# A change to a kernel

A Trainium2 kernel in Tile for eight cores. Each change is traced through the code before it is run; then its result is given, and at the end why.

## The inputs

From the reference program:

~~~python
kernel_name = 'mk_pixart_seq_d1_seqx_r4_846424'
~~~

The reference program's inputs, by name, type and shape, before any split over the cores:

~~~text
x: bfloat16 [32, 256, 256]
cond_1024: bfloat16 [32, 256]
ctx_1024: bfloat16 [32, 256, 256]
L0_xcond_W_mod: bfloat16 [256, 1536]
L0_xcond_b_mod: bfloat16 [1536]
L0_xcond_W_qkv: bfloat16 [256, 768]
L0_xcond_b_qkv: bfloat16 [768]
L0_xcond_W_proj: bfloat16 [256, 256]
L0_xcond_b_proj: bfloat16 [256]
L0_xcond_W_qc: bfloat16 [256, 256]
L0_xcond_b_qc: bfloat16 [256]
L0_xcond_W_kvc: bfloat16 [256, 512]
L0_xcond_b_kvc: bfloat16 [512]
L0_xcond_W_cproj: bfloat16 [256, 256]
L0_xcond_b_cproj: bfloat16 [256]
L0_xcond_W_mlp1: bfloat16 [256, 1024]
L0_xcond_b_mlp1: bfloat16 [1024]
L0_xcond_W_mlp2: bfloat16 [1024, 256]
L0_xcond_b_mlp2: bfloat16 [256]
~~~

## The kernel

This version passes the check below. Lines that stand in the diff are not repeated here, as marked.

~~~python
import numpy as np
from concourse import bass, mybir
from concourse.kernels.custom_comms.mesh import tile_mesh_allgather_device
BF = mybir.dt.bfloat16
F32 = mybir.dt.float32
ACT = mybir.ActivationFunctionType
ALU = mybir.AluOpType
ET = mybir.EngineType
LN_EPS = 1e-6
NB = 4
EXP_SET = "natural_log_exp_and_others"
GELU_SET = "gelu_apprx_tanh_and_others"
P = "L0_xcond_"
def input_shard_spec():
    s = ("core_a", "core_b", "hbm")
    return {"x": (s, None, None), "ctx_1024": (s, None, None), "cond_1024": (s, None)}
class Kern:
    def __init__(self, tc, ins, outs):
        self.tc, self.nc, self.ins, self.out = tc, tc.nc, ins, outs[0]
    def w(self, name):
        return self.ins[P + name]
    def load_w(self, eng, name, cols=None):
        src = self.w(name)
        K, N = src.shape
        k = K // 128
        t = self.const.tile([128, k, N], BF, name="sb_" + name)
        eng.dma_start(out=t[:], in_=src.rearrange("(k p) n -> p k n", p=128))
        return t
    def setup(self):
# ... lines 30 to 114 stand in the diff
        ps = self.ps.tile([128, 512], F32, name="pmod", tag="ot")
# ... lines 116 to 126 stand in the diff
        nc = self.nc
# ... lines 128 to 161 stand in the diff
        st = wk.tile([128, 2, 6], F32, name="st", tag="st", bufs=6)
        mv = wk.tile([128, 2, 2], F32, name="mv", tag="mv", bufs=6)
        for t in range(2):
# ... lines 165 to 184 stand in the diff
        ps = self.ps.tile([128, 2, 256], BF, name="pT", tag="ot")
        for f in range(2):
            for t in range(2):
                nc.tensor.transpose(ps[:, f, t * 128:(t + 1) * 128], src[:, t, f * 128:(f + 1) * 128], self.ident[:])
        o = self.wk.tile([128, 2, 256], BF, name=name, tag=name, bufs=bufs)
        if mod is None:
            nc.vector.tensor_copy(out=o[:], in_=ps[:])
        else:
            m = self.mod[mod]
            for f in range(2):
# ... lines 195 to 213 stand in the diff
            for k in range(2):
                nc.tensor.matmul(ps[:, m * 256:(m + 1) * 256], lhsT=W[:, k, col0 + m * 128:col0 + (m + 1) * 128], rhs=src[:, k, :],
                                 start=k == 0, stop=k == 1)
        kz = self.wk.tile([128, 2, 512], BF, name="kz", tag="kz" + key[0], bufs=2 if key[0] == "s" else 4)
        for par in range(2):
            nc.vector.tensor_scalar(out=kz[:, par, :], in0=ps[:], scalar1=self.mask[:, par:par + 1], scalar2=None, op0=ALU.mult)
        self.kz[key] = kz
    def v_proj(self, key, src, W, col0):
        nc = self.nc
        ps = self.ps.tile([128, 2, 256], F32, name="pv", tag="ot")
        for t in range(2):
            for k in range(2):
                nc.tensor.matmul(ps[:, t, :], lhsT=src[:, k, t * 128:(t + 1) * 128], rhs=W[:, k, col0:col0 + 256],
                                 start=k == 0, stop=k == 1)
        nc.vector.tensor_copy(out=self.vx[key][:, :, :, 0:16], in_=ps[:].rearrange("p t (h d) -> p t h d", d=16))
    def head_id(self, i):
# ... lines 230 to 249 stand in the diff
        o = self.ps.tile([128, 2, 8, 17], F32, name="po", tag="ot")
        for i in range(8 * f, 8 * f + 8):
            _, par, j = self.head_id(i)
            hl = 2 * j + par
            pt = self.pt.pop((key, i))
            for t in range(2):
                for kb in range(2):
                    nc.tensor.matmul(o[:, t, hl, :], lhsT=pt[:, kb * 256 + t * 128:kb * 256 + t * 128 + 128],
                                     rhs=self.vx[key][:, kb, f * 8 + hl, :], start=kb == 0, stop=kb == 1)
        r = self.R[:, (0 if a == "s" else NB) + b, f]
# ... lines 260 to 268 stand in the diff
        W = self.Wpg[b] if a == "s" else self.Wcproj
        src = self.T["at" + a, b]
# ... lines 271 to 468 stand in the diff
    with tc.sbuf_pool(name="const", bufs=1) as const, tc.sbuf_pool(name="wk", bufs=2) as wk:
        K.const, K.wk = const, wk
        with tc.psum_pool(name="psc", bufs=5) as psc, tc.psum_pool(name="ps", bufs=3) as ps:
            K.psc, K.ps = psc, ps
            K.run()
        every = const.tile([128, 8, NB * 512], BF, name="every")
        tile_mesh_allgather_device(tc, every[:], K.y[:].rearrange("p b t h -> p (b t h)"), "R p f -> S p R f",
                                   replica_groups=[list(range(8))])
        ov = outs[0].rearrange("(r b) (t p) h -> p r b t h", r=8, p=128)
        for r in range(8):
            nc.sync.dma_start(out=ov[:, r], in_=every[:, r, :].rearrange("p (b t h) -> p b t h", b=NB, t=2))
~~~

## The check

Each version is built for the chip and then run in the instruction-level simulator with its race detector on. The run must end, and the outputs must be finite and agree with the reference within bounds. A version can fail by a data race, a semaphore race, a deadlock, NaN or inf, wrong values, a read of memory that it has not written, or a refusal by the build. The simulator fills memory that was never written with NaN and refuses most reads of bytes that still belong to an earlier tile. Tile gives a tile its slot at its first write; tiles of one tag take their slots in the order in which the code first writes them, while other ready work may be reordered; a deadlock over slots is found when the kernel is built.

## Change 1, to the kernel above

~~~diff
--- before.py
+++ after.py
@@ -30,85 +30,106 @@
         nc, tc, ins = self.nc, self.tc, self.ins
         c = self.const
         nc.scalar.preload_act_table_set(EXP_SET)
-        self.x = [c.tile([128, 2, 256], BF, name=f"x{b}") for b in range(NB)]
-        self.ctx = [c.tile([128, 2, 256], BF, name=f"c{b}") for b in range(NB)]
-        def ldx(eng, t, src, b):
-            eng.dma_start(out=t[b][:], in_=src[b].rearrange("(t p) h -> p t h", p=128))
-        ldx(nc.sync, self.x, ins["x"], 0)
-        cT = c.tile([128, 2, NB], BF, name="cT")
-        for k in range(2):
-            nc.scalar.dma_start(out=cT[:, k, :], in_=ins["cond_1024"][:, k * 128:(k + 1) * 128].rearrange("b p -> p b"))
-        wmod = self.w("W_mod")
-        self.Wmod = c.tile([128, 2, 1536], BF, name="Wmod")
-        nc.sync.dma_start(out=self.Wmod[:, :, 0:512], in_=wmod[:, 0:512].rearrange("(k p) n -> p k n", p=128))
-        rows = c.tile([128, 128], BF, name="brows")
-        nc.gpsimd.memset(rows[:], 0.0)
-        off = 0
-        self.bcol = {}
-        for n, lo, hi in (("b_mod", 0, 1536), ("b_qkv", 0, 256), ("b_qkv", 512, 768), ("b_qc", 0, 256),
-                          ("b_kvc", 256, 512), ("b_mlp1", 0, 1024)):
-            nb = (hi - lo) // 128
-            nc.scalar.dma_start(out=rows[off:off + nb, :], in_=self.w(n)[lo:hi].rearrange("(r c) -> r c", c=128))
-            self.bcol[(n, lo)] = off
-            off += nb
-        nc.sync.dma_start(out=(t := c.tile([128, 2, 768], BF, name="Wqkv"))[:],
-                          in_=self.w("W_qkv").rearrange("(k p) n -> p k n", p=128))
-        self.Wqkv = t
-        ldx(nc.sync, self.ctx, ins["ctx_1024"], 0)
-        for b in range(1, NB):
-            ldx(nc.sync, self.x, ins["x"], b)
-        nc.sync.dma_start(out=self.Wmod[:, :, 512:1536], in_=wmod[:, 512:1536].rearrange("(k p) n -> p k n", p=128))
-        self.Wproj = self.load_w(nc.sync, "W_proj")
-        self.Wkvc = self.load_w(nc.sync, "W_kvc")
-        self.Wqc = self.load_w(nc.sync, "W_qc")
-        for b in range(1, NB):
-            ldx(nc.sync, self.ctx, ins["ctx_1024"], b)
-        bc = {}
-        for n, lo in (("b_proj", 0), ("b_cproj", 0), ("b_mlp2", 0), ("b_mod", 512), ("b_mod", 1280)):
-            t = c.tile([128, 256], BF, name=f"bc_{n}{lo}")
-            nc.gpsimd.dma_start(out=t[:], in_=self.w(n)[lo:lo + 256].partition_broadcast(128))
-            bc[(n, lo)] = t
-        self.bc = bc
-        self.Wcproj = self.load_w(nc.sync, "W_cproj")
-        self.W1 = self.load_w(nc.sync, "W_mlp1")
-        self.W2 = self.load_w(nc.sync, "W_mlp2")
-        idf = c.tile([128, 128], BF, name="ident")
-        nc.vector.memset(idf[:], 1.0)
-        nc.gpsimd.affine_select(out=idf[:], in_=idf[:], pattern=[[-1, 128]], compare_op=ALU.is_equal, fill=0.0, base=0,
-                                channel_multiplier=1)
-        self.ident = idf
+        self.ident = c.tile([128, 128], BF, name="ident")
+        nc.gpsimd.memset(self.ident[:], 1.0)
+        nc.gpsimd.affine_select(out=self.ident[:], in_=self.ident[:], pattern=[[-1, 128]], compare_op=ALU.is_equal, fill=0.0,
+                                base=0, channel_multiplier=1)
+        self.warm = c.tile([128, 512], BF, name="warm")
+        nc.vector.memset(self.warm[:], 0.0)
+        self.mhalf = c.tile([128, 2], F32, name="mhalf")
+        nc.vector.memset(self.mhalf[:], -0.5)
+        self.ones = c.tile([1, 256], BF, name="ones")
+        nc.vector.memset(self.ones[:], 1.0)
         mk = c.tile([128, 4, 2, 16], BF, name="mk_src")
         nc.vector.memset(mk[:], 0.0)
         nc.vector.memset(mk[:, :, 0, :], 1.0)
-        prod = c.tile([128, 128], F32, name="mk_prod")
-        nc.vector.tensor_tensor(out=prod[:], in0=idf[:], in1=mk[:].rearrange("p a b c -> p (a b c)"), op=ALU.mult)
-        self.mask = c.tile([128, 2], F32, name="mask")
-        nc.vector.reduce_sum(out=self.mask[:, 0:1], in_=prod[:], axis=mybir.AxisListType.X)
-        nc.vector.tensor_scalar(out=self.mask[:, 1:2], in0=self.mask[:, 0:1], scalar1=-1.0, scalar2=1.0, op0=ALU.mult, op1=ALU.add)
-        self.epsc = c.tile([128, 1], F32, name="epsc")
-        nc.vector.memset(self.epsc[:], LN_EPS)
-        e = c.tile([128, 2, NB], F32, name="sl_e")
-        nc.scalar.activation(out=e[:], in_=cT[:], func=ACT.Exp, scale=-1.0)
-        nc.vector.tensor_scalar(out=e[:], in0=e[:], scalar1=1.0, scalar2=None, op0=ALU.add)
-        nc.vector.reciprocal(out=e[:], in_=e[:])
-        self.scT = c.tile([128, 2, NB], BF, name="scT")
-        nc.vector.tensor_tensor(out=self.scT[:], in0=cT[:], in1=e[:], op=ALU.mult)
+        self.mk = mk
+        x, ctx, wmod = ins["x"], ins["ctx_1024"], self.w("W_mod")
+        x0 = c.tile([128, 1, 2, 256], BF, name="x0")
+        xr = c.tile([128, NB - 1, 2, 256], BF, name="xr")
+        c0 = c.tile([128, 1, 2, 256], BF, name="c0")
+        cr = c.tile([128, NB - 1, 2, 256], BF, name="cr")
+        self.x = [x0[:, 0]] + [xr[:, b] for b in range(NB - 1)]
+        self.ctx = [c0[:, 0]] + [cr[:, b] for b in range(NB - 1)]
+        def tok(src, lo, hi):
+            return src[lo:hi].rearrange("b (t p) h -> p b t h", p=128)
+        nc.sync.dma_start(out=x0[:], in_=tok(x, 0, 1))
+        self.cond = c.tile([2 * NB, 128], BF, name="cond")
+        nc.scalar.dma_start(out=self.cond[:], in_=ins["cond_1024"].rearrange("b (k c) -> (b k) c", c=128))
+        self.Wmod = c.tile([128, 2, 1536], BF, name="Wmod")
+        nc.sync.dma_start(out=self.Wmod[:, :, 0:512], in_=wmod[:, 0:512].rearrange("(k p) n -> p k n", p=128))
+        self.rowsA = c.tile([12, 128], BF, name="rowsA")
+        nc.scalar.dma_start(out=self.rowsA[:], in_=self.w("b_mod").rearrange("(r c) -> r c", c=128))
+        self.Wqkv = self.load_w(nc.sync, "W_qkv")
+        self.brow = {}
+        def row(eng, n, lo, hi):
+            t = c.tile([1, hi - lo], BF, name=f"row_{n}{lo}")
+            eng.dma_start(out=t[:], in_=self.w(n)[lo:hi].unsqueeze(0))
+            self.brow[n, lo] = t
+        row(nc.scalar, "b_qkv", 0, 256)
+        nc.sync.dma_start(out=xr[:], in_=tok(x, 1, NB))
+        nc.sync.dma_start(out=self.Wmod[:, :, 512:1536], in_=wmod[:, 512:1536].rearrange("(k p) n -> p k n", p=128))
+        self.rowsB = c.tile([12, 128], BF, name="rowsB")
+        row(nc.sync, "b_mod", 512, 768)
+        row(nc.sync, "b_proj", 0, 256)
+        nc.sync.dma_start(out=self.rowsB[0:2, :], in_=self.w("b_qkv")[512:768].rearrange("(r c) -> r c", c=128))
+        nc.sync.dma_start(out=self.rowsB[2:4, :], in_=self.w("b_kvc")[256:512].rearrange("(r c) -> r c", c=128))
+        nc.sync.dma_start(out=self.rowsB[4:12, :], in_=self.w("b_mlp1").rearrange("(r c) -> r c", c=128))
+        self.Wproj = self.load_w(nc.sync, "W_proj")
+        row(nc.sync, "b_qc", 0, 256)
+        self.Wqc = self.load_w(nc.sync, "W_qc")
+        nc.sync.dma_start(out=c0[:], in_=tok(ctx, 0, 1))
+        self.Wkvc = self.load_w(nc.sync, "W_kvc")
+        self.Wcproj = self.load_w(nc.sync, "W_cproj")
+        row(nc.sync, "b_cproj", 0, 256)
+        nc.sync.dma_start(out=cr[:], in_=tok(ctx, 1, NB))
+        row(nc.sync, "b_mod", 1280, 1536)
+        row(nc.sync, "b_mlp2", 0, 256)
+        self.W1 = self.load_w(nc.sync, "W_mlp1")
+        self.W2 = self.load_w(nc.sync, "W_mlp2")
         self.vx = {}
-        for a in ("s", "c"):
-            for b in range(NB):
+        for b in range(NB):
+            for a in ("s", "c"):
                 t = c.tile([128, 2, 16, 17], BF, name=f"vx{a}{b}")
                 nc.gpsimd.memset(t[:, :, :, 16:17], 1.0)
                 self.vx[a, b] = t
         self.R = c.tile([128, 2 * NB, 2, 2, 8], F32, name="Rall")
-        self.bT = c.tile([128, 40], F32, name="bT")
-        self.bTb = c.tile([128, 40], BF, name="bTb")
-        self.rows, self.nrows = rows, off
+    def masks(self):
+        nc, c = self.nc, self.const
+        prod = c.tile([128, 128], F32, name="mk_prod")
+        nc.vector.tensor_tensor(out=prod[:], in0=self.ident[:], in1=self.mk[:].rearrange("p a b c -> p (a b c)"), op=ALU.mult)
+        self.mask = c.tile([128, 2], F32, name="mask")
+        nc.vector.reduce_sum(out=self.mask[:, 0:1], in_=prod[:], axis=mybir.AxisListType.X)
+        nc.vector.tensor_scalar(out=self.mask[:, 1:2], in0=self.mask[:, 0:1], scalar1=-1.0, scalar2=1.0, op0=ALU.mult, op1=ALU.add)
+        self.sel = c.tile([NB, NB, 128], BF, name="sel")
+        nc.vector.tensor_copy(out=self.sel[:], in_=self.ident[0:NB, 0:NB].unsqueeze(2).to_broadcast([NB, NB, 128]))
+    def warm_up(self, n):
+        ps = self.ps.tile([128, 512], F32, name="pw", tag="ot")
+        for _ in range(n):
+            self.nc.tensor.matmul(ps[:], lhsT=self.warm[:, 0:128], rhs=self.warm[:], start=True, stop=True)
+    def silu(self):
+        nc, c = self.nc, self.const
+        e = c.tile([2 * NB, 128], F32, name="sl_e")
+        nc.scalar.activation(out=e[:], in_=self.cond[:], func=ACT.Exp, scale=-1.0)
+        nc.vector.tensor_scalar(out=e[:], in0=e[:], scalar1=1.0, scalar2=None, op0=ALU.add)
+        nc.vector.reciprocal(out=e[:], in_=e[:])
+        s = c.tile([2 * NB, 128], BF, name="sl_s")
+        nc.vector.tensor_tensor(out=s[:], in0=self.cond[:], in1=e[:], op=ALU.mult)
+        ps = self.ps.tile([128, 2, 256], BF, name="psl", tag="ot")
+        nc.tensor.transpose(ps[:, 0, 0:2 * NB], s[:], self.ident[0:2 * NB, 0:2 * NB])
+        nc.tensor.transpose(ps[:, 0, 16:28], self.rowsA[:], self.ident[0:12, 0:12])
+        self.scT = c.tile([128, NB, 2], BF, name="scT")
+        nc.vector.tensor_copy(out=self.scT[:], in_=ps[:, 0, 0:2 * NB].rearrange("p (b k) -> p b k", k=2))
+        self.bA = c.tile([128, 12], F32, name="bA")
+        nc.vector.tensor_copy(out=self.bA[:], in_=ps[:, 0, 16:28])
     def bias_T(self):
-        nc = self.nc
+        nc, c = self.nc, self.const
         ps = self.ps.tile([128, 2, 256], BF, name="pbT", tag="ot")
-        nc.tensor.transpose(ps[:, 0, 0:128], self.rows[:], self.ident[:])
-        nc.vector.tensor_copy(out=self.bT[:, 0:self.nrows], in_=ps[:, 0, 0:self.nrows])
-        nc.vector.tensor_copy(out=self.bTb[:, 0:self.nrows], in_=ps[:, 0, 0:self.nrows])
+        nc.tensor.transpose(ps[:, 0, 0:12], self.rowsB[:], self.ident[0:12, 0:12])
+        self.b1 = c.tile([128, 8], F32, name="b1")
+        self.bv = c.tile([128, 4], BF, name="bv")
+        nc.vector.tensor_copy(out=self.bv[:], in_=ps[:, 0, 0:4])
+        nc.vector.tensor_copy(out=self.b1[:], in_=ps[:, 0, 4:12])
     def mod_cols(self, which):
         nc, c = self.nc, self.const
         base = 0 if which == 0 else 768
@@ -116,11 +137,11 @@
         for i in range(4):
             for k in range(2):
                 nc.tensor.matmul(ps[:, i * NB:(i + 1) * NB], lhsT=self.Wmod[:, k, base + i * 128: base + (i + 1) * 128],
-                                 rhs=self.scT[:, k, :], start=k == 0, stop=k == 1)
+                                 rhs=self.scT[:, :, k], start=k == 0, stop=k == 1)
         t = c.tile([128, 4, NB], F32, name=f"mod{which}")
-        o = self.bcol["b_mod", 0] + base // 128
+        o = base // 128
         nc.vector.tensor_tensor(out=t[:], in0=ps[:, 0:4 * NB].rearrange("p (i b) -> p i b", b=NB),
-                                in1=self.bT[:, o:o + 4].unsqueeze(2).to_broadcast([128, 4, NB]), op=ALU.add)
+                                in1=self.bA[:, o:o + 4].unsqueeze(2).to_broadcast([128, 4, NB]), op=ALU.add)
         nc.vector.tensor_scalar(out=t[:, 2:4, :], in0=t[:, 2:4, :], scalar1=1.0, scalar2=None, op0=ALU.add)
         self.mod[which] = t
     def gate_bc(self, which, b):
@@ -128,34 +149,36 @@
         lo = 512 if which == 0 else 1280
         ps = self.ps.tile([128, 512], F32, name="pg", tag="ot")
         for k in range(2):
-            nc.tensor.matmul(ps[:, 0:256], lhsT=self.scT[:, k, b:b + 1].to_broadcast([128, 128]), rhs=self.Wmod[:, k, lo:lo + 256],
-                             start=k == 0, stop=k == 1)
-        t = self.const.tile([128, 256], BF if which == 0 else F32, name=f"gate{which}_{b}")
-        nc.vector.tensor_tensor(out=t[:], in0=ps[:, 0:256], in1=self.bc["b_mod", lo][:], op=ALU.add)
-        self.gate[which, b] = t
+            nc.tensor.matmul(ps[:, 0:256], lhsT=self.scT[:, b, k:k + 1].to_broadcast([128, 128]), rhs=self.Wmod[:, k, lo:lo + 256],
+                             start=k == 0, stop=False)
+        nc.tensor.matmul(ps[:, 0:256], lhsT=self.ones[:, 0:128], rhs=self.brow["b_mod", lo][:], start=False, stop=True)
         if which == 0:
             wg = self.const.tile([128, 2, 256], BF, name=f"Wpg{b}")
-            nc.vector.tensor_tensor(out=wg[:], in0=self.Wproj[:], in1=t[:].unsqueeze(1).to_broadcast([128, 2, 256]), op=ALU.mult)
+            nc.vector.tensor_tensor(out=wg[:], in0=self.Wproj[:], in1=ps[:, 0:256].unsqueeze(1).to_broadcast([128, 2, 256]), op=ALU.mult)
             self.Wpg[b] = wg
-            ba = self.const.tile([128, 256], F32, name=f"ba{b}")
-            nc.gpsimd.tensor_tensor(out=ba[:], in0=self.beff["s"][:], in1=t[:], op=ALU.mult)
-            xb = self.const.tile([128, 2, 256], F32, name=f"xb{b}")
-            nc.gpsimd.tensor_tensor(out=xb[:], in0=self.x[b][:], in1=ba[:].unsqueeze(1).to_broadcast([128, 2, 256]), op=ALU.add)
-            self.xb[b] = xb
         else:
-            bm = self.const.tile([128, 256], F32, name=f"bm{b}")
-            nc.gpsimd.tensor_tensor(out=bm[:], in0=self.bc["b_mlp2", 0][:], in1=t[:], op=ALU.mult)
-            self.bm[b] = bm
+            t = self.const.tile([128, 256], F32, name=f"gate{b}")
+            nc.vector.tensor_copy(out=t[:], in_=ps[:, 0:256])
+            self.gate[b] = t
     def beff_row(self, a):
-        nc = self.nc
-        col = self.bcol[("b_qkv", 512) if a == "s" else ("b_kvc", 256)]
-        W = self.Wproj if a == "s" else self.Wcproj
+        nc, c = self.nc, self.const
+        W, n, col = (self.Wproj, NB, 0) if a == "s" else (self.Wcproj, 1, 2)
         ps = self.ps.tile([128, 512], F32, name="pbe", tag="ot")
         for k in range(2):
-            nc.tensor.matmul(ps[:, 0:256], lhsT=self.bTb[:, col + k:col + k + 1].to_broadcast([128, 128]), rhs=W[:, k, :],
-                             start=k == 0, stop=k == 1)
-        t = self.const.tile([128, 256], F32, name=f"beff{a}")
-        nc.vector.tensor_tensor(out=t[:], in0=ps[:, 0:256], in1=self.bc["b_proj" if a == "s" else "b_cproj", 0][:], op=ALU.add)
+            nc.tensor.matmul(ps[0:n, 0:256], lhsT=self.bv[:, col + k:col + k + 1].to_broadcast([128, n]), rhs=W[:, k, :],
+                             start=k == 0, stop=False)
+        nc.tensor.matmul(ps[0:n, 0:256], lhsT=self.ones[:, 0:n], rhs=self.brow["b_proj" if a == "s" else "b_cproj", 0][:],
+                         start=False, stop=True)
+        t = c.tile([n, 256], BF, name=f"beff{a}")
+        if a == "s":
+            for k in range(2):
+                nc.tensor.matmul(ps[0:n, 256:512], lhsT=self.scT[:, :, k], rhs=self.Wmod[:, k, 512:768], start=k == 0, stop=False)
+            nc.tensor.matmul(ps[0:n, 256:512], lhsT=self.ones[:, 0:n], rhs=self.brow["b_mod", 512][:], start=False, stop=True)
+            g = c.tile([n, 256], F32, name="gate0")
+            nc.vector.tensor_copy(out=g[:], in_=ps[0:n, 256:512])
+            nc.vector.tensor_tensor(out=t[:], in0=ps[0:n, 0:256], in1=g[:], op=ALU.mult)
+        else:
+            nc.vector.tensor_copy(out=t[:], in_=ps[0:n, 0:256])
         self.beff[a] = t
     def ln_stats(self, src, key):
         nc, wk = self.nc, self.wk
@@ -165,20 +188,18 @@
             nc.vector.bn_stats(out=st[:, t, :], in_=src[:, t, :])
         for t in range(2):
             nc.vector.bn_aggr(out=mv[:, t, :], in_=st[:, t, :])
-        nm = wk.tile([128, 2], F32, name="nm", tag="nm", bufs=6)
-        nc.vector.tensor_scalar(out=nm[:], in0=mv[:, :, 0], scalar1=-1.0, scalar2=None, op0=ALU.mult)
-        self.lnst[key] = (mv, nm)
+        self.lnst[key] = mv
     def ln_apply(self, src, key, eng=None):
         nc, wk = self.nc, self.wk
-        mv, nm = self.lnst[key]
+        mv = self.lnst[key]
         rs = wk.tile([128, 2], F32, name="rs", tag="rs", bufs=6)
-        nc.scalar.activation(out=rs[:], in_=mv[:, :, 1], func=ACT.Ln, bias=self.epsc[:])
-        nc.scalar.activation(out=rs[:], in_=rs[:], func=ACT.Exp, scale=-0.5)
-        xn = wk.tile([128, 2, 256], BF, name="xn", tag="xn", bufs=4)
+        nc.gpsimd.tensor_scalar(out=rs[:], in0=mv[:, :, 1], scalar1=LN_EPS, scalar2=None, op0=ALU.add)
+        nc.gpsimd.tensor_tensor(out=rs[:], in0=rs[:], in1=self.mhalf[:], op=ALU.pow)
+        xn = wk.tile([128, 2, 256], BF, name="xn", tag="xn", bufs=6)
         eng = eng or nc.gpsimd
         for t in range(2):
-            eng.tensor_scalar(out=xn[:, t, :], in0=src[:, t, :], scalar1=nm[:, t:t + 1], scalar2=rs[:, t:t + 1],
-                              op0=ALU.add, op1=ALU.mult)
+            eng.tensor_scalar(out=xn[:, t, :], in0=src[:, t, :], scalar1=mv[:, t, 0:1], scalar2=rs[:, t:t + 1],
+                              op0=ALU.subtract, op1=ALU.mult)
         self.xn[key] = xn
     def transpose_to(self, key, src, name, mod=None, b=None, bufs=3):
         nc = self.nc
@@ -195,19 +216,18 @@
                 nc.vector.tensor_scalar(out=o[:, f, :], in0=ps[:, f, :], scalar1=m[:, 2 + f, b:b + 1], scalar2=m[:, f, b:b + 1],
                                         op0=ALU.mult, op1=ALU.add)
         self.T[key] = o
-    def q_proj(self, key, src, W, col0, bcol):
+    def q_proj(self, key, src, W, col0, brow):
         nc = self.nc
         ps = self.ps.tile([128, 512], F32, name="pq", tag="ot")
         for m in range(2):
             for k in range(2):
                 nc.tensor.matmul(ps[:, m * 256:(m + 1) * 256], lhsT=W[:, k, col0 + m * 128:col0 + (m + 1) * 128], rhs=src[:, k, :],
-                                 start=k == 0, stop=k == 1)
+                                 start=k == 0, stop=False)
+            nc.tensor.matmul(ps[:, m * 256:(m + 1) * 256], lhsT=brow[:, m * 128:(m + 1) * 128], rhs=self.ones[:], start=False, stop=True)
         q = self.wk.tile([128, 2, 256], BF, name="qT", tag="qT", bufs=3)
-        for m in range(2):
-            nc.vector.tensor_scalar(out=q[:, m, :], in0=ps[:, m * 256:(m + 1) * 256], scalar1=self.bT[:, bcol + m:bcol + m + 1],
-                                    scalar2=None, op0=ALU.add)
+        nc.vector.tensor_copy(out=q[:], in_=ps[:].rearrange("p (f n) -> p f n", f=2))
         self.q[key] = q
-    def k_proj(self, key, src, W, col0, fast=False):
+    def k_proj(self, key, src, W, col0):
         nc = self.nc
         ps = self.ps.tile([128, 512], F32, name="pk", tag="ot")
         for m in range(2):
@@ -230,20 +250,27 @@
         f, r = divmod(i, 8)
         par, j = divmod(r, 4)
         return f, par, j
-    def scores(self, key, heads):
+    def scores(self, key, i0, widths):
         nc = self.nc
         q, kz = self.q[key], self.kz[key]
-        pss = {i: self.psc.tile([128, 512], F32, name="sc", tag="sc") for i in heads}
+        tiles, where, i = [], {}, i0
+        for w in widths:
+            ps = self.psc.tile([128, w, 512], F32, name="sc", tag=f"sc{w}", bufs=2 if w == 2 else 1)
+            tiles.append((ps, i, w))
+            for n in range(w):
+                where[i] = ps[:, n]
+                i += 1
         for kb in range(2):
-            for i in heads:
+            for i in where:
                 f, par, j = self.head_id(i)
-                nc.tensor.matmul(pss[i][:, kb * 256:(kb + 1) * 256],
+                nc.tensor.matmul(where[i][:, kb * 256:(kb + 1) * 256],
                                  lhsT=kz[32 * j:32 * j + 32, par, f * 256 + kb * 128:f * 256 + kb * 128 + 128],
                                  rhs=q[32 * j:32 * j + 32, f, :], start=True, stop=True)
-        for i in heads:
-            pt = self.wk.tile([128, 512], BF, name="pt", tag="pt", bufs=20)
-            nc.scalar.activation(out=pt[:], in_=pss[i][:], func=ACT.Exp, scale=0.25)
-            self.pt[key, i] = pt
+        for ps, i, w in tiles:
+            pt = self.wk.tile([128, w, 512], BF, name="pt", tag=f"pt{w}", bufs=10 if w == 2 else 8)
+            nc.scalar.activation(out=pt[:], in_=ps[:], func=ACT.Exp, scale=0.25)
+            for n in range(w):
+                self.pt[key, i + n] = pt[:, n]
     def av(self, key, f):
         nc = self.nc
         a, b = key
@@ -260,9 +287,8 @@
         nc.vector.reciprocal(out=r, in_=o[:, :, :, 16])
         if f == 0:
             self.at[key] = self.wk.tile([128, 2, 256], BF, name="at", tag="at", bufs=3)
-        for t in range(2):
-            nc.vector.tensor_tensor(out=self.at[key][:, t, f * 128:(f + 1) * 128].rearrange("p (h d) -> p h d", d=16),
-                                    in0=o[:, t, :, 0:16], in1=r[:, t, :].unsqueeze(2).to_broadcast([128, 8, 16]), op=ALU.mult)
+        nc.vector.tensor_tensor(out=self.at[key][:, :, f * 128:(f + 1) * 128].rearrange("p t (h d) -> p t h d", d=16),
+                                in0=o[:, :, :, 0:16], in1=r.unsqueeze(3).to_broadcast([128, 2, 8, 16]), op=ALU.mult)
     def proj(self, key, nm):
         nc = self.nc
         a, b = key
@@ -271,198 +297,208 @@
         ps = self.ps.tile([128, 2, 256], F32, name="pp", tag="ot")
         for t in range(2):
             for k in range(2):
-                nc.tensor.matmul(ps[:, t, :], lhsT=src[:, k, t * 128:(t + 1) * 128], rhs=W[:, k, :], start=k == 0, stop=k == 1)
-        res = self.xb[b] if a == "s" else self.x1p[b]
-        o = self.wk.tile([128, 2, 256], F32, name=nm, tag=nm, bufs=2)
-        nc.vector.tensor_tensor(out=o[:], in0=ps[:], in1=res[:], op=ALU.add)
+                nc.tensor.matmul(ps[:, t, :], lhsT=src[:, k, t * 128:(t + 1) * 128], rhs=W[:, k, :], start=k == 0, stop=False)
+            bl = self.sel[:, b, :] if a == "s" else self.ones[:, 0:128]
+            nc.tensor.matmul(ps[:, t, :], lhsT=bl, rhs=self.beff[a][:], start=False, stop=True)
+        res = self.x[b] if a == "s" else self.x1[b][:]
+        o = self.wk.tile([128, 2, 256], F32, name=nm, tag=nm, bufs=4)
+        nc.vector.tensor_tensor(out=o[:], in0=ps[:], in1=res, op=ALU.add)
+        (self.x1 if a == "s" else self.x2)[b] = o
         self.ln_stats(o, (nm, b))
-        o2 = self.wk.tile([128, 2, 256], F32, name=nm + "p", tag=nm + "p", bufs=4)
-        add = self.beff["c"] if a == "s" else self.bm[b]
-        if a == "s":
-            self.x1[b], self.x1p[b] = o, o2
-        else:
-            self.x2[b], self.x2p[b] = o, o2
-        return lambda: nc.gpsimd.tensor_tensor(out=o2[:], in0=o[:], in1=add[:].unsqueeze(1).to_broadcast([128, 2, 256]), op=ALU.add)
-    def mlp1(self, bs, m):
+        self.ln_apply(o, (nm, b), nc.vector if key == ("c", NB - 1) else None)
+    def mlp1(self, bs, g):
         nc = self.nc
         n = len(bs)
-        ps = self.ps.tile([128, 512], F32, name="ph", tag="ot")
-        for k in range(2):
-            for i, b in enumerate(bs):
-                nc.tensor.matmul(ps[:, i * 256:(i + 1) * 256], lhsT=self.W1[:, k, m * 128:(m + 1) * 128], rhs=self.T["x2", b][:, k, :],
-                                 start=k == 0 and i == 0, stop=k == 1, skip_group_check=True)
-        if m == 0:
+        w = 4 // n
+        if g == 0:
             for b in bs:
                 self.h[b] = self.wk.tile([128, 8, 256], BF, name="hT", tag="hT", bufs=3)
-        c = self.bcol["b_mlp1", 0] + m
-        for i, b in enumerate(bs):
-            nc.scalar.activation(out=self.h[b][:, m, :], in_=ps[:, i * 256:(i + 1) * 256], func=ACT.Gelu_apprx_tanh, bias=self.bT[:, c:c + 1])
+        ps = self.psc.tile([128, 2, 512], F32, name="ph", tag="sc2", bufs=2)
+        pv = ps[:].rearrange("p a b -> p (a b)").rearrange("p (m i c) -> p m i c", m=w, i=n)
+        for mi in range(w):
+            m = g * w + mi
+            for i, b in enumerate(bs):
+                for k in range(2):
+                    nc.tensor.matmul(pv[:, mi, i, :], lhsT=self.W1[:, k, m * 128:(m + 1) * 128], rhs=self.T["x2", b][:, k, :],
+                                     start=k == 0, stop=k == 1)
+                nc.scalar.activation(out=self.h[b][:, m, :], in_=pv[:, mi, i, :], func=ACT.Gelu_apprx_tanh, bias=self.b1[:, m:m + 1])
     def mlp2(self, b):
         nc = self.nc
         ps = self.ps.tile([128, 2, 256], F32, name="py", tag="ot")
         for t in range(2):
             for k in range(8):
-                nc.tensor.matmul(ps[:, t, :], lhsT=self.h[b][:, k, t * 128:(t + 1) * 128], rhs=self.W2[:, k, :], start=k == 0, stop=k == 7)
+                nc.tensor.matmul(ps[:, t, :], lhsT=self.h[b][:, k, t * 128:(t + 1) * 128], rhs=self.W2[:, k, :], start=k == 0, stop=False)
+            nc.tensor.matmul(ps[:, t, :], lhsT=self.ones[:, 0:128], rhs=self.brow["b_mlp2", 0][:], start=False, stop=True)
         y = self.wk.tile([128, 2, 256], F32, name="y0", tag="y0", bufs=2)
-        nc.vector.tensor_tensor(out=y[:], in0=ps[:], in1=self.gate[1, b][:].unsqueeze(1).to_broadcast([128, 2, 256]), op=ALU.mult)
-        nc.vector.tensor_tensor(out=self.y[:, b, :, :], in0=y[:], in1=self.x2p[b][:], op=ALU.add)
+        nc.vector.tensor_tensor(out=y[:], in0=ps[:], in1=self.gate[b][:].unsqueeze(1).to_broadcast([128, 2, 256]), op=ALU.mult)
+        nc.vector.tensor_tensor(out=self.y[:, b, :, :], in0=y[:], in1=self.x2[b][:], op=ALU.add)
     def run(self):
         tc, nc = self.tc, self.nc
-        for n in "mod gate Wpg xb bm beff lnst xn T q kz pt at x1 x1p x2 x2p h".split():
+        for n in "mod gate Wpg beff lnst xn T q kz pt at x1 x2 h".split():
             setattr(self, n, {})
         self.y = self.const.tile([128, NB, 2, 256], BF, name="yout")
-        self.setup()
-        PEC = 0.513
         tasks = []
-        def T(name, cost, deps, emit, prio, bank=0.9):
-            tasks.append(dict(name=name, cost=cost, deps=deps, emit=emit, prio=prio, bank=bank))
-        LNL, TL = 2300, 1500
-        T("bT", 200, [], self.bias_T, -20)
-        T("mod0", 600, [("bT", 400)], lambda: self.mod_cols(0), -19)
+        def T(name, stages, deps, emit, prio, bank=True):
+            tasks.append(dict(name=name, stages=stages, deps=deps, emit=emit, prio=prio, bank=bank))
+        C = 0.47
         order = [("s", 0), ("s", 1), ("s", 2), ("c", 0), ("s", 3), ("c", 1), ("c", 2), ("c", 3)]
         start = {k: i * 16 for i, k in enumerate(order)}
+        load = dict(cond=2400, x0=2400, xr=5500, wmod=3700, wqkv=5000, wmodr=7000, rowsB=8000, wproj=8500, wqc=9000, c0=9500,
+                    wkvc=10000, wcproj=10500, cr=11000, w1=12500, w2=13500)
+        T("mask", [("DVE", 600)], [], self.masks, -40, False)
+        T("warm", [("PE", 3500)], [], lambda: self.warm_up(8), -39)
+        T("silu", [("ACT", 100), ("DVE", 600), ("PE", 100), ("DVE", 200)], ["cond"], self.silu, -30)
+        T("bT", [("PE", 100), ("DVE", 200)], ["rowsB"], self.bias_T, 0)
+        T("mod0", [("PE", 600), ("DVE", 250)], ["silu", "wmod"], lambda: self.mod_cols(0), -28)
+        LN, AP = 820, 1250
         for b in range(NB):
             pr = start["s", b] - 20
             def lnx(b=b):
                 self.ln_stats(self.x[b], ("x", b))
                 self.ln_apply(self.x[b], ("x", b), nc.vector if b == 0 else None)
-            T(f"lnx{b}", 0, [], lnx, pr, None)
-            T(f"xT{b}", 270, [(f"lnx{b}", LNL), ("mod0", 500)], lambda b=b: self.transpose_to(("x", b), self.xn["x", b], "xT", 0, b), pr)
-            T(f"qs{b}", 525, [(f"xT{b}", 1200)], lambda b=b: self.q_proj(("s", b), self.T["x", b], self.Wqkv, 0, self.bcol["b_qkv", 0]), pr)
-            T(f"ks{b}", 525, [(f"xT{b}", 1200)], lambda b=b: self.k_proj(("s", b), self.T["x", b], self.Wqkv, 256), pr)
-            T(f"vs{b}", 525, [(f"xT{b}", 1200)], lambda b=b: self.v_proj(("s", b), self.T["x", b], self.Wqkv, 512), pr + 10)
-        T("beffs", 270, [("bT", 400)], lambda: self.beff_row("s"), 2)
-        T("beffc", 270, [("bT", 400)], lambda: self.beff_row("c"), 6)
-        T("mod1", 600, [("bT", 400)], lambda: self.mod_cols(1), 30)
+            T(f"lnx{b}", [("DVE", LN), ("POOL", 150), ("DVE", 520)] if b == 0 else [("DVE", LN), ("POOL", AP)], ["x0" if b == 0 else "xr"], lnx,
+              pr - (12 if b == 0 else 6), False)
+            T(f"xT{b}", [("PE", 512 * C), ("DVE", 640)], [f"lnx{b}", "mod0"], lambda b=b: self.transpose_to(("x", b), self.xn["x", b], "xT", 0, b), pr)
+            T(f"qs{b}", [("PE", 1536 * C), ("DVE", 600)], [f"xT{b}", "wqkv"],
+              lambda b=b: self.q_proj(("s", b), self.T["x", b], self.Wqkv, 0, self.brow["b_qkv", 0]), pr)
+            T(f"ks{b}", [("PE", 1024 * C), ("DVE", 1316)], [f"xT{b}", "wqkv"], lambda b=b: self.k_proj(("s", b), self.T["x", b], self.Wqkv, 256), pr)
+            T(f"vs{b}", [("PE", 1024 * C), ("DVE", 600)], [f"xT{b}", "wqkv"], lambda b=b: self.v_proj(("s", b), self.T["x", b], self.Wqkv, 512), pr + 8)
+        T("beffs", [("PE", 1500 * C), ("DVE", 700)], ["bT", "wproj", "wmodr", "silu"], lambda: self.beff_row("s"), 2)
+        T("beffc", [("PE", 768 * C), ("DVE", 340)], ["bT", "wcproj"], lambda: self.beff_row("c"), 30)
+        T("mod1", [("PE", 600), ("DVE", 250)], ["silu", "wmodr"], lambda: self.mod_cols(1), 50)
         for b in range(NB):
-            T(f"g0{b}", 270, [("beffs", 700)], lambda b=b: self.gate_bc(0, b), start["s", b] + 4)
-            T(f"g1{b}", 270, [], lambda b=b: self.gate_bc(1, b), start["c", b] - 2)
-            pr = start["c", b] - 18
+            T(f"g0{b}", [("PE", 768 * C), ("DVE", 610)], ["silu", "wmodr", "wproj"], lambda b=b: self.gate_bc(0, b), start["s", b] + 6)
+            T(f"g1{b}", [("PE", 768 * C), ("DVE", 340)], ["silu", "wmodr"], lambda b=b: self.gate_bc(1, b), start["c", b] + 8)
+            pr = start["c", b] - 14
             def lnc(b=b):
                 self.ln_stats(self.ctx[b], ("k", b))
                 self.ln_apply(self.ctx[b], ("k", b))
-            T(f"lnc{b}", 0, [], lnc, pr, None)
-            T(f"cT{b}", 270, [(f"lnc{b}", LNL)], lambda b=b: self.transpose_to(("k", b), self.xn["k", b], "cT"), pr)
-            T(f"kc{b}", 525, [(f"cT{b}", 1100)], lambda b=b: self.k_proj(("c", b), self.T["k", b], self.Wkvc, 0), pr)
-            T(f"vc{b}", 525, [(f"cT{b}", 1100)], lambda b=b: self.v_proj(("c", b), self.T["k", b], self.Wkvc, 256), pr + 4)
-        later = {}
+            T(f"lnc{b}", [("DVE", LN), ("POOL", AP)], ["c0" if b == 0 else "cr", f"HEAD{max(start['c', b] - 30, 0)}"], lnc, pr - 6, False)
+            T(f"cT{b}", [("PE", 512 * C), ("DVE", 600)], [f"lnc{b}"], lambda b=b: self.transpose_to(("k", b), self.xn["k", b], "cT"), pr)
+            T(f"kc{b}", [("PE", 1024 * C), ("DVE", 1316)], [f"cT{b}", "wkvc"], lambda b=b: self.k_proj(("c", b), self.T["k", b], self.Wkvc, 0), pr)
+            T(f"vc{b}", [("PE", 1024 * C), ("DVE", 600)], [f"cT{b}", "wkvc"], lambda b=b: self.v_proj(("c", b), self.T["k", b], self.Wkvc, 256), pr + 4)
         for a in "sc":
             for b in range(NB):
+                last = (a, b) == ("c", NB - 1)
                 pr = start[a, b] + (6 if a == "s" else 10)
+                if last:
+                    pr = 60
                 for f in range(2):
-                    T(f"av{a}{b}{f}", 850, [(f"E{a}{b}{f * 8 + 7}", 250)] + ([(f"v{a}{b}", 900)]),
-                      lambda a=a, b=b, f=f: self.av((a, b), f), pr)
-                T(f"aT{a}{b}", 270, [(f"av{a}{b}1", 1700)], lambda a=a, b=b: self.transpose_to(("at" + a, b), self.at[a, b], "aT"), pr)
+                    T(f"av{a}{b}{f}", [("PE", 700), ("DVE", 450)], [f"E{a}{b}{f * 8 + 7}", f"v{a}{b}"], lambda a=a, b=b, f=f: self.av((a, b), f), pr)
+                T(f"aT{a}{b}", [("PE", 512 * C), ("DVE", 600)], [f"av{a}{b}1"], lambda a=a, b=b: self.transpose_to(("at" + a, b), self.at[a, b], "aT"), pr)
                 nm = "x1" if a == "s" else "x2"
-                def pj(a=a, b=b, nm=nm):
-                    later[a, b] = self.proj((a, b), nm)
-                T(f"pj{a}{b}", 525, [(f"aT{a}{b}", 1100), (f"g0{b}" if a == "s" else f"g1{b}", 1500)] + ([("beffc", 500)] if a == "s" else []), pj, pr)
-                def lnp(a=a, b=b, nm=nm):
-                    self.ln_apply((self.x1 if a == "s" else self.x2)[b], (nm, b), nc.vector if (a, b) == ("c", 3) else None)
-                    later[a, b]()
-                T(f"ln{nm}{b}", 0, [(f"pj{a}{b}", 1900)], lnp, pr, None)
+                T(f"pj{a}{b}", [("PE", 1536 * C), ("DVE", 610 + LN)] + ([("POOL", 150), ("DVE", 640)] if last else [("POOL", AP)]),
+                  [f"aT{a}{b}"] + ([f"g0{b}", "beffs"] if a == "s" else ["beffc", "wcproj"]), lambda a=a, b=b, nm=nm: self.proj((a, b), nm), pr)
                 md = None if a == "s" else 1
-                T(f"{nm}T{b}", 270, [(f"ln{nm}{b}", 1800)] + ([] if a == "s" else [("mod1", 500)]),
+                T(f"{nm}T{b}", [("PE", 512 * C), ("DVE", 620)], [f"pj{a}{b}"] + ([] if a == "s" else ["mod1"]),
                   lambda b=b, nm=nm, md=md: self.transpose_to((nm, b), self.xn[nm, b], nm + "T", md, b), pr)
                 if a == "s":
-                    T(f"qc{b}", 525, [(f"x1T{b}", 1100)], lambda b=b: self.q_proj(("c", b), self.T["x1", b], self.Wqc, 0, self.bcol["b_qc", 0]), pr)
+                    T(f"qc{b}", [("PE", 1536 * C), ("DVE", 600)], [f"x1T{b}", "wqc"],
+                      lambda b=b: self.q_proj(("c", b), self.T["x1", b], self.Wqc, 0, self.brow["b_qc", 0]), pr)
         groups = [((0, 1), 112), ((2,), 128), ((3,), 128)]
         gate_at = {}
         for bs, at in groups:
-            for m in range(8):
-                T(f"m1{bs[0]}_{m}", 270 * len(bs), [(f"x2T{b}", 1200) for b in bs] + [(f"HEAD{at}", 0)], lambda bs=bs, m=m: self.mlp1(bs, m), 105 + bs[0], 1.2)
+            ng = 4 if len(bs) == 2 else 2
+            for g in range(ng):
+                T(f"m1{bs[0]}_{g}", [("PE", 2048 * C), ("ACT", 4 * 295)], [f"x2T{b}" for b in bs] + [f"HEAD{at}", "w1", "bT"],
+                  lambda bs=bs, g=g: self.mlp1(bs, g), 105 + bs[0], "sc2")
             for b in bs:
-                T(f"m2{b}", 2150, [(f"m1{bs[0]}_7", 1200)], lambda b=b: self.mlp2(b), 108 + b, 1.5)
-            gate_at.setdefault(at, []).append([f"m1{bs[0]}_{m}" for m in range(8)])
-        with tc.manual_schedule(engines={ET.PE, ET.Activation}):
-            self.simulate(tasks, order, start, gate_at)
-    def simulate(self, tasks, order, start, gate_at):
+                T(f"m2{b}", [("PE", 4608 * C), ("DVE", 1210)], [f"m1{bs[0]}_{ng - 1}", f"g1{b}", "w2"], lambda b=b: self.mlp2(b), 108 + b)
+            gate_at.setdefault(at, []).append([f"m1{bs[0]}_{g}" for g in range(ng)])
+        with tc.manual_schedule(engines={ET.PE, ET.Activation, ET.DVE, ET.Pool}):
+            self.setup()
+            self.simulate(tasks, order, gate_at, load)
+    def simulate(self, tasks, order, gate_at, load):
         nc = self.nc
         heads = [(k, i) for k in order for i in range(16)]
-        NH, RING, G = len(heads), 5, 3
-        fin, E = {}, [None] * NH
-        t, act, n = 0.0, 0.0, 0
-        banks = [0.0, 0.0, 0.0]
+        NH, LAT = len(heads), 130
+        fin = dict(load)
+        fin["HEAD0"] = 0
+        eng = dict(PE=0.0, DVE=700.0, POOL=1800.0, ACT=1400.0)
+        n = 0
+        ring = {"ot": [0.0] * 3, "sc2": [0.0] * 2, "sc1": [0.0]}
+        burst = {0: (2, 1), 3: (2,), 5: (2, 1)}
         pend = sorted(tasks, key=lambda d: d["prio"])
         gelu_mode = False
-        fin["HEAD128"] = fin["HEAD112"] = None
-        log = []
+        self.log = log = []
         def ready(d):
             r = 0.0
-            for nm, lag in d["deps"]:
-                if fin.get(nm) is None:
+            for nm in d["deps"]:
+                if nm not in fin:
                     return None
-                r = max(r, fin[nm] + lag)
+                r = max(r, fin[nm] + LAT)
+            if d["bank"]:
+                r = max(r, min(ring["sc2" if d["bank"] == "sc2" else "ot"]) + LAT)
             return r
         while n < NH or pend:
-            if n in gate_at and fin.get(f"HEAD{n}") is None:
-                fin[f"HEAD{n}"] = t
-            blocked = n in gate_at and any(nm not in fin for g in gate_at[n] for nm in g)
-            g = 0
-            if n < NH and not blocked:
+            t = eng["PE"]
+            fin.setdefault(f"HEAD{n}", t)
+            for m in range(n):
+                fin.setdefault(f"HEAD{m}", t)
+            tr = None
+            if n < NH and not (n in gate_at and any(nm not in fin for g in gate_at[n] for nm in g)):
                 (a, b), i = heads[n]
-                g = min(G, 8 - i % 8, NH - n)
-                g = min(g, 4)
-                ok = [fin.get(f"q{a}{b}"), fin.get(f"k{a}{b}")]
-                if None in ok:
-                    tr = None
-                else:
-                    last = n + g - 1 - RING
-                    tr = max(ok[0] + 900, ok[1] + 1400, E[last] + 150 if last >= 0 else 0)
-            else:
-                tr = None
+                if f"q{a}{b}" in fin and f"k{a}{b}" in fin:
+                    tr = max(fin[f"q{a}{b}"], fin[f"k{a}{b}"]) + LAT
+                    for w in burst[i % 8]:
+                        tr = max(tr, min(ring[f"sc{w}"]) + LAT)
             if tr is not None and tr <= t + 50:
                 if gelu_mode:
                     nc.scalar.preload_act_table_set(EXP_SET)
                     gelu_mode = False
-                    act += 1300
-                self.scores((a, b), list(range(i, i + g)))
-                t = max(t, tr) + 110 + 270 + 110
-                for k in range(g):
-                    act = max(act, t + 200) + 480
-                    E[n + k] = act
-                    fin[f"E{a}{b}{i + k}"] = act
+                    eng["ACT"] += 1300
+                ws = burst[i % 8]
+                self.scores((a, b), i, ws)
+                t = eng["PE"] = max(t, tr) + 108 + 4 * 64 + 108
                 log.append((round(t), f"S{a}{b}:{i}"))
-                n += g
+                for w in ws:
+                    eng["ACT"] = max(eng["ACT"], t + LAT) + 112 + 366 * w
+                    r = ring[f"sc{w}"]
+                    r[r.index(min(r))] = eng["ACT"]
+                    for _ in range(w):
+                        fin[f"E{a}{b}{i}"] = eng["ACT"]
+                        i += 1
+                        n += 1
                 continue
             best, cand = None, []
             for d in pend:
                 r = ready(d)
                 if r is None:
                     continue
-                if d["bank"] is not None:
-                    r = max(r, min(banks))
-                cand.append(r)
+                e0 = d["stages"][0][0]
+                if e0 != "PE":
+                    r = max(r, eng[e0])
                 if r <= t + 30:
                     best = d
                     break
+                cand.append(r)
             if best is None:
                 nxt = [r for r in cand if r > t] + ([tr] if tr is not None else [])
                 assert nxt, ("stuck", t, n, [d["name"] for d in pend])
-                t = min(nxt)
+                eng["PE"] = min(nxt)
                 continue
             d = best
             pend.remove(d)
-            if d["name"].startswith("m1"):
-                if not gelu_mode:
-                    nc.scalar.preload_act_table_set(GELU_SET)
-                    gelu_mode = True
-                    act = max(act, t) + 1300
+            if d["name"].startswith("m1") and not gelu_mode:
+                nc.scalar.preload_act_table_set(GELU_SET)
+                gelu_mode = True
+                eng["ACT"] = max(eng["ACT"], t) + 1300
             d["emit"]()
-            t += d["cost"]
-            if d["name"].startswith("m1"):
-                act = max(act, t + 200) + 360 * (d["cost"] // 270)
-                end = act
-            else:
-                end = t
-            if d["bank"] is not None:
-                banks[banks.index(min(banks))] = end + d["bank"] * 1000
-            if d["name"].startswith("ln"):
-                act += 200
-            fin[d["name"]] = end
+            e = max(t, ready(d)) - LAT
+            for g, c in d["stages"]:
+                if not (g == "ACT" and d["name"].startswith("m1")):
+                    e += LAT
+                    e = eng[g] = max(e, eng[g]) + c
+                else:
+                    e = eng[g] = max(e + LAT, eng[g] + c)
+                if g == "PE" and d["name"] == "warm":
+                    pass
+            if d["bank"]:
+                r = ring["sc2" if d["bank"] == "sc2" else "ot"]
+                r[r.index(min(r))] = e if d["name"][:2] != "pj" else e - 1000
+            fin[d["name"]] = e
             log.append((round(t), d["name"]))
-        self.log = log
-        self.est = t
+        self.est = dict(eng)
 def kernel(tc, ins, outs):
     nc = tc.nc
     K = Kern(tc, ins, outs)
~~~

### Trace

1. The hunks, in order.
 - `setup`: inputs become `x0`, `xr`, `c0`, `cr`; biases become `[1, n]` rows plus `rowsA`/`rowsB` of 12 rows; new `warm`, `mhalf`, `ones`.
 - New `masks`, `warm_up`, `silu`; `bias_T` reworked. All but `masks` use PSUM tag `ot`.
 - `mod_cols`, `gate_bc`, `beff_row`: `scT` is `[128, NB, 2]`, and in `gate_bc` and `beff_row` bias comes from a K=1 matmul.
 - `ln_stats`/`ln_apply`: Pool `pow`; `xn` gets 6 buffers.
 - `q_proj`, `k_proj`: matmul bias; unused argument dropped.
 - `scores`: PSUM tags `sc2`, `sc1`; SBUF tags `pt2` (10), `pt1` (8).
 - `av`, `proj`, `mlp1`, `mlp2`: merged multiply, `sel` rows, `sc2` for `mlp1`, matmul bias for `mlp2`.
 - `run`, `simulate`: manual order now covers DVE and Pool as well.

2. PSUM space. `sc2` is 2 buffers of `[128, 2, 512]` F32, 4 banks. `sc1` is one bank, and `ot` has three. The total is 8 of 8, and `mlp1` reuses `sc2` with the same shape. It fits exactly.

3. Bias layouts. `"b (k c) -> (b k) c"` puts row 2b+k on partition 2b+k; the transpose and `"p (b k) -> p b k"` give `scT[:, b, k]`. `rhs=self.scT[:, :, k]` is [128, 4]. `rowsB` 0:2 is the self v bias, 2:4 the cross v bias, 4:12 the MLP bias. `bv` columns 0 and 2 and `b1` from 4:12 match. `bA` offset `base // 128` gives 0 and 6, with four columns each inside 12. Transpose outputs hold 8 or 12 elements from even starts, so the Trainium skill's rule on 2-byte transposes writing pairs is met.

4. Does a new accumulation group lose its bits? The Trainium skill's PSUM page says a starting matmul clears the bits of its whole bank in the written quadrants. In `q_proj`, m=0 runs start, k=1, bias with `stop=True` before m=1 starts. `beff_row` finishes columns 0:256 before starting 256:512. `proj` and `mlp2` finish t=0 first. No group is open when another starts.

5. Values. `sel[k, b, :]` is `ident[k, b]`, so `lhsT=self.sel[:, b, :]` against `beff["s"]` `[4, 256]` selects row b, already multiplied by `g`. `Wpg` carries the same gate, so x + gate·(proj + bias) is kept. The cross path adds `beff["c"]` once. `mlp2` adds its bias before the gate. `ln_apply` computes (x − mean)·(var + eps)^−0.5. `mhalf` is written in `setup`. `av` has `r` as [128, 2, 8], broadcast to [128, 2, 8, 16], matching `o[:, :, :, 0:16]`.

6. Operand legality. Each DVE `tensor_tensor` has at most one PSUM input, for example `ps` with `g`, with `Wproj`, or with `res`. Pool touches only `mv`, `rs`, `mhalf`, `src`, `xn`, all in SBUF. Matmul pairs are BF. Whether Pool takes `ALU.pow` is not stated by the Trainium skill; no printed line contradicts it.

7. `mlp1`: n=2 gives w=2 and four groups; n=1 gives w=4 and two groups. Either way m covers 0..7 and `pv` covers 1024 columns. ACT reads one half of a bank before PE writes the other; Tile orders same-bank accesses of two engines within a tensor.

8. Can DVE in written order deadlock on a slot? `kzs` has 2 buffers and `qT` 3, while `simulate` models neither. Emitting `ks2` before the last burst of s0 would park DVE on the slot of `kz` s0, and PE could then run out of `ot`. The order has to be worked out.
 - t=130: `warm`, PE to 3630. Then `mask`, then `silu` (PE 5060, DVE 5390), `lnx0` at 5390 (DVE 7140), `mod0` at 5520, `mod1` at 7130.
 - `xT0` at 7730, `g10`, `bT`, `qs0` at 8880, `ks0` at 9602 (DVE 11648), `vs0`, `beffs`.
 - s0 bursts: head 0 at 11778, 3 at 12250, 5 at 13832, 8 at 15998, 11 at 16470, 13 at about 18052.
 - `lnx1` waits for DVE: the gate tasks keep DVE ahead of PE time, and it is emitted only at 16942. `lnx2` follows at 18562.
 So `ks1` and `ks2` are written after the last s0 burst.

9. Next trips. `xT1` 19272, `qs1` 20918, `ks1` 21640; s1 bursts run from 23816 to 30343. `qs2` 26342 and `ks2` 27064 take slots already free of s0. `lnx3` has still not been emitted at 30815, so `ks3` comes after s1 completes. `qc0` is at 30815, when only q of s2 is otherwise live. s2 bursts run from 32509 to about 38912, again with `lnx3` unwritten. Afterwards c0 is live, then c1 and s3 may join; a fourth, c2, must pass `av`, `aT`, `pj` and `x1T` of s2, which by the spacing seen lands after the c0 scores. This closes for the stretch traced; the tail is an estimate.

10. The `pt` slots. Each 8 heads use three `pt2` and two `pt1`. The 11th `pt2` appears at head 27 after the first. `avs00` is emitted at n=13, `avs10` at n=29 (limit 43), `avs11` at n=37 (limit 51). For c1, priority 90 precedes the c3 chain at 98, and the gaps during c1 and c2 heads precede head 107. Margin exists.

11. Other tags. `x2T` has 3 buffers: the fourth follows head 128, and `gate_at[112]` has forced `m10_*` out before that. `h` has 3: `m20` precedes `m13` at equal priority by stable sort. `x1` and `x2` have 4 for four batches. `xn` holds at most two live tiles in the traced part. `lnx0` with DVE waits on Pool, whose input is the earlier `bn_aggr`.

12. First reads. `mask` (priority −40) is emitted at 3630, before any `k_proj` or `proj`. `brow` and `beff` names exist through `setup`, `beffs` and `beffc` dependencies. `warm` results are never read. HEAD18, 50, 66 and 82 are filled by `for m in range(n)`, so `lnc` becomes ready.

13. Weighing. The riskiest new thing is written order on DVE against `kz` with two buffers. Steps 8 and 9 close it for the stretch traced, because `lnx1` to `lnx3` are emitted late enough. Remaining doubt is the late part of the order and the `pow` instruction. A pass is forecast.

Verdict before the run: it passes the check (chance of passing: 77 in 100).

### Result

The version deadlocked.

~~~text
concourse.bass_interp.DeadlockException: Deadlock detected!
Tile gate0_302 (needed by I-303, InstTensorCopy from kernel.py::178) is waiting for a slot of tag 'gate0' (without tag= or offset=, a tile's tag is its name) of pool 'const' (bufs=1); all of that tag's slots are held by gate0_263.
Tile pbe_336 (needed by I-337, InstMatmult from kernel.py::168) is waiting for a slot of tag 'ot' of pool 'ps' (bufs=3); all of that tag's slots are held by pbe_294, pg_324, pg_330.
If the tiles on a line above must be live at the same time, raise bufs= for their tag or give some of them another tag.
Core 0, ins I-304, InstTensorTensor from kernel.py::179 deadlocked waiting for instruction I-303, InstTensorCopy from kernel.py::178 to complete in instruction I-304
Core 0, ins I-329, InstTensorTensor from kernel.py::157 deadlocked waiting for instruction I-304, InstTensorTensor from kernel.py::179 to start in instruction I-329
Core 0, ins I-335, InstTensorTensor from kernel.py::157 deadlocked waiting for instruction I-329, InstTensorTensor from kernel.py::157 to start in instruction I-335
Core 0, ins I-338, InstMatmult from kernel.py::168 deadlocked waiting for instruction I-337, InstMatmult from kernel.py::168 to start in instruction I-338
Core 0, ins I-339, InstMatmult from kernel.py::170 deadlocked waiting for instruction I-338, InstMatmult from kernel.py::168 to start in instruction I-339
Core 0, ins I-341, InstTensorCopy from kernel.py::181 deadlocked waiting for instruction I-339, InstMatmult from kernel.py::170 to complete in instruction I-341
Core 0, ins I-341, InstTensorCopy from kernel.py::181 deadlocked waiting for instruction I-335, InstTensorTensor from kernel.py::157 to start in instruction I-341
Core 0, ins I-344, InstMatmult from kernel.py::266 deadlocked waiting for instruction I-339, InstMatmult from kernel.py::170 to start in instruction I-344
[cut]
~~~

## Trying a fix

No step of the trace looked at tile names. Pool `const` has `bufs=1`, and a tile without a tag uses its name. Change 1 names the gate of `gate_bc(1, b)` `gate{b}`, so b=0 gives `gate0`, which `beff_row("s")` also uses. `g10` is written before `beffs` (step 8), so `gate0_263` takes the slot and is read until `mlp2(0)`. `gate0_302` (I-303, line 178) cannot start. I-304 waits for it, the `Wpg` multiplies I-329 and I-335 wait behind on DVE, and `pbe_294`, `pg_324`, `pg_330` keep `ot` full; `pbe_336` (I-337) then stops PE before `mlp2(0)`. The message is cut after I-344. The repair can separate the tags: both tiles have to live at once, and renaming the four-row one touches one line. No other printed `const` name repeats this way.

~~~diff
--- before.py
+++ after.py
@@ -175,5 +175,5 @@
                 nc.tensor.matmul(ps[0:n, 256:512], lhsT=self.scT[:, :, k], rhs=self.Wmod[:, k, 512:768], start=k == 0, stop=False)
             nc.tensor.matmul(ps[0:n, 256:512], lhsT=self.ones[:, 0:n], rhs=self.brow["b_mod", 512][:], start=False, stop=True)
-            g = c.tile([n, 256], F32, name="gate0")
+            g = c.tile([n, 256], F32, name="gate_rows")
             nc.vector.tensor_copy(out=g[:], in_=ps[0:n, 256:512])
             nc.vector.tensor_tensor(out=t[:], in0=ps[0:n, 0:256], in1=g[:], op=ALU.mult)
~~~

The copy at line 178 gets a slot of its own, so DVE moves on and frees the three `ot` tiles. The cost is one `[4, 256]` F32 tile, 1 KiB per partition, and no instruction or order changes. What remains is what the first fault could hide: written order against the slots of `kz`, `qT` and the `pt` tags late in the kernel, and the Pool `pow`. The traced margins favour a pass. Chance of passing: 71 in 100.

The patched version passed the check.

The run confirms that a name of its own ends the deadlock, and that no written-order fault was hidden behind it; the patched version was not run on a chip. The patch cures the fault and gives up nothing but 1 KiB per partition. "both tiles have to live at once" holds only for the written order, `g10` before `beffs`.

## Why change 1 failed

The rule comes from the message: without `tag=` or `offset=` a tile's tag is its name, and `const` has `bufs=1`. A second tile of that name waits for the first one's last read.

Here that read also depends on the second tile: `mlp2(0)` needs `x2`, hence the self-attention `proj`, which reads `self.beff["s"]`, the product written from `g`. The cycle stands even without the full `ot` slots.

Before the change the gates were named `name=f"gate{which}_{b}"`, all distinct, and `beff_row` made no gate tile.

On a chip. The build stops while the instructions are being ordered, so no program exists and nothing reaches a chip.

The trace in hindsight. Step 11 is the gap: "Other tags" covers `x2T`, `h`, `x1`, `x2` and `xn`, all in `wk`, and no step compares the tile names in `const`, although step 1 begins with many new tiles there. Evaluating `f"gate{b}"` at b=0 beside the literal `name="gate0"` shows the clash.

Step 8 even wrote down the fatal order: "`g10`, `bT`, `qs0` at 8880, `ks0` at 9602 (DVE 11648), `vs0`, `beffs`". It asked the right question, whether DVE in written order can park on a slot, but put it only to `kz` and `qT`.

Step 5 read both gates for values and step 12 checked that `beff` names exist; neither compared tile names. Step 13 therefore ranked `kz` as the riskiest place. The `pow` doubt of step 6 is in the patched version too, which passed the simulator. Step 6's list of what Pool touches is incomplete: Pool also writes `self.ident` and the `vx` tiles in `setup`. Both are in SBUF, so its point about PSUM stands. Had `beffs` been written first, its short-lived `g` would have released the slot after its multiply (not run).

To carry over. When a change adds or renames tiles that have neither `tag=` nor `offset=`, expand every f-string name over its loop values and compare it with all other names and tags of that pool. Where more tiles share a tag than it has `bufs`, check whether the last use that would free a slot depends, through data or through an engine's written order, on the tile that waits for it.
